# A change to a kernel

A Trainium2 kernel in raw Bass. Each change is traced through the code before it is run; then its result is given, and at the end why.

## The inputs

From the reference program:

~~~python
kernel_name = 'mk_flamingo_gated_d1_seqx_r2_90e205'
~~~

The reference program's inputs, by name, type and shape:

~~~text
x: float32 [4, 1024, 512]
ctx_1024: float32 [4, 1024, 512]
mask_Bx1xSxS2_ik1: int32 [4, 1, 1024, 1024]
g_xattn: float32 [1]
g_ffn: float32 [1]
L0_xattn_adj: float32 [1024, 1024]
L0_xattn_Wq: float32 [512, 512]
L0_xattn_bq: float32 [512]
L0_xattn_Wk: float32 [512, 512]
L0_xattn_bk: float32 [512]
L0_xattn_Wv: float32 [512, 512]
L0_xattn_bv: float32 [512]
L0_xattn_Wo: float32 [512, 512]
L0_xattn_bo: float32 [512]
L0_ffn_cn_w1: float32 [512, 512]
L0_ffn_cn_b1: float32 [512]
L0_ffn_cn_w2: float32 [512, 256]
L0_ffn_cn_b2: float32 [256]
L0_ffn_cn_w3: float32 [256, 128]
L0_ffn_cn_b3: float32 [128]
L0_ffn_cn_w4: float32 [128, 1]
L0_ffn_cn_b4: float32 [1]
L0_ffn_gc_w1: float32 [512, 256]
L0_ffn_gc_b1: float32 [256]
L0_ffn_gc_w2: float32 [256, 128]
L0_ffn_gc_b2: float32 [128]
L0_ffn_gc_w3: float32 [128, 1]
L0_ffn_gc_b3: float32 [1]
L0_ffn_adaptive_range: float32 [1]
~~~

## The kernel

This version passes the check below. Parts that the changes do not touch are left out, as marked.

~~~python
from contextlib import ExitStack
from dataclasses import dataclass
from typing import Any
import numpy as np
import concourse.bass as bass
from concourse import mybir
P = 128
F32 = mybir.dt.float32
F32R = mybir.dt.float32r
I32 = mybir.dt.int32
ALU = mybir.AluOpType
ACT = mybir.ActivationFunctionType
B, S, E, H = 4, 1024, 512, 16
D = E // H
TOK = B * S
ET = E // P
HPG = P // D
CH = 512
NCH = TOK // CH
TT = CH // P
# ... lines 21 to 28 left out
SB_FIRST, SB_END = 16512, 229344
SB_AM = SB_FIRST + 512
# ... lines 31 to 39 left out
def wait(eng, sem, value):
    if isinstance(value, int) and value <= 0:
        return
    eng.wait_ge(sem, value)
# ... lines 44 to 49 left out
        self.nc, self.offset, self.end = nc, offset, end
    def __call__(self, name, shape, dt=F32):
        size = 4 * int(np.prod(shape[1:]))
        at, self.offset = self.offset, self.offset + (size + 31) // 32 * 32
        assert self.offset <= self.end, (name, self.offset, self.end)
        return self.nc.alloc_sbuf_tensor_at(name, shape, dt, offset=at)
# ... lines 56 to 86 left out
def load_weighted(sp, w, n):
# ... lines 88 to 95 left out
    for h in range(HPG):
        row = h * (S // P) + half * TT
# ... lines 98 to 116 left out
    for part, tile in enumerate((w.hi, w.lo)):
        sp.dma_start(w.parts[part, g * P:(g + 1) * P, at:at + CH], tile[:]).then_inc(w.stored, 16)
def make_identity(pool, ident, filled, ready):
    pool.memset(ident[:], 0.0).then_inc(filled, 1)
    pool.wait_ge(filled, 1)
    pool.affine_select(out=ident[:], in_=ident[:], compare_op=ALU.not_equal, fill=1.0,
                       base=0, pattern=[[-1, P]], channel_multiplier=1).then_inc(ready, 1)
def three_pass(pe, acc, w_hi, w_lo, r_hi, r_lo, first, last):
    pe.matmul(acc, w_hi, r_hi, start=first, stop=False)
    pe.matmul(acc, w_lo, r_hi, start=False, stop=False)
    return pe.matmul(acc, w_hi, r_lo, start=False, stop=last)
def project_phase(nc, x, ctxT, WqT, bq, WkT, bk, WvT, bv, adj, mask, q_parts, k_parts, v_all, ident, am, k_first, q_first, v_first, stored, v_stored, small, g_xattn, g_ffn):
    with ExitStack() as ctx:
        low, outputs = Placer(nc, SB_Q1, SB_REST), Placer(nc, SB_REST, SB_REST + 24576)
        sb = Placer(nc, SB_REST + 24576, SB_SMALL)
        def sem(name):
            return ctx.enter_context(nc.semaphore(name))
        stage = sb("p_stage", [P, 2, ET, E])
        w_hi = low("p_w_hi", [P, 3, ET, E], F32R)
        w_lo = sb("p_w_lo", [P, 3, ET, E], F32R)
# ... lines 137 to 154 left out
        acc = ctx.enter_context(nc.psum_tensor("p_acc", [P, 4, CH], F32))
# ... lines 156 to 264 left out
        def _(pe):
# ... lines 266 to 274 left out
            def first_keys():
                pe.wait_ge(acc_read, 4)
                for t in range(ET):
                    pe.wait_ge(c_lo_ready, t + 1)
                    pe.wait_ge(w_lo_ready, t + 1)
                    for m in range(4):
                        ms = slice(m * P, (m + 1) * P)
# ... lines 282 to 320 left out
        def _(act):
# ... lines 322 to 338 left out
            def high_parts(c, n0, bias):
                for m in range(4):
                    wait(act, stored[m], 64 * c + (32 if n0 else 0))
                    act.wait_ge(acc_ready, NACC * c + n0 + m + 1)
                    act.activation(out_hi[:, m, :], acc[:, (n0 + m) % 4, :], ACT.Identity,
                                   bias=bias[:, m:m + 1]).then_inc(hi_ready, 1)
# ... lines 345 to 429 left out
def attention_phase(nc, x, adj, mask, small, small_arrays, bo, WoT, cn_w1, q_parts, k_parts, v_all, ident, am, k_first, q_first, v_first, stored, v_stored,
# ... lines 431 to 446 left out
    with ExitStack() as ctx:
        def sem(name):
            return ctx.enter_context(nc.semaphore(name))
# ... lines 450 to 456 left out
        sb = Placer(nc, SB_REST, SB_SMALL)
# ... lines 458 to 528 left out
        def _(sp):
# ... lines 530 to 533 left out
            def load_small():
                b1, b2, b3, b4, w4, gb1, gb2, gb3, gw3, adaptive_range = small_arrays
# ... lines 536 to 609 left out
        def _(pool):
# ... lines 611 to 636 left out
            def add_bias(c):
                if c == 0:
                    pool.wait_ge(bo_loaded, 16)
                    pool.tensor_tensor(gated_bo[:], gated_bo[:], small.gate_x[:].to_broadcast([P, E]), ALU.mult).then_inc(bo_ready, 1)
                    pool.wait_ge(bo_ready, 1)
                pool.wait_ge(st_loaded, 16 * (c + 1))
                pool.tensor_tensor(st_rows[:], st_rows[:], gated_bo[:].unsqueeze(1).to_broadcast([P, TT, E]), ALU.add).then_inc(bo_added, 1)
            def prepare_small():
# ... lines 645 to 647 left out
                pool.tensor_scalar(small.range_7[:], small.range_3[:], 0.7, 0.0, ALU.mult, ALU.add).then_inc(small_halved, 1)
# ... lines 649 to 652 left out
            def split_wo():
                pool.wait_ge(wo_loaded, 16)
                pool.wait_ge(am_built, KT * (B - 1))
                pool.tensor_scalar(wo_t[:], wo_raw[:], SPLITTER, 0.0, ALU.mult, ALU.add).then_inc(wo_step, 1)
                pool.wait_ge(wo_step, 1)
                pool.tensor_tensor(wo_d[:], wo_t[:], wo_raw[:], ALU.subtract).then_inc(wo_step, 1)
                pool.wait_ge(wo_step, 2)
                pool.tensor_tensor(wo_hi[:], wo_t[:], wo_d[:], ALU.subtract).then_inc(wo_step, 1)
                pool.wait_ge(wo_step, 3)
                pool.tensor_tensor(wo_lo[:], wo_raw[:], wo_hi[:].bitcast(F32), ALU.subtract).then_inc(wo_step, 1)
# ... lines 663 to 703 left out
        def _(pe):
            pe.sem_inc(rinvT_ps_ready, 1)
            def scores(p, r):
# ... lines 707 to 710 left out
                if r % UG == 0:
                    wait(pe, k_loaded[par], 48 * (p + par))
                if r % UB == 0:
                    wait(pe, q_loaded[qb], 48 * (2 * p + par + (qb > 0)))
                wait(pe, neg_ready, u - 1)
# ... lines 716 to 720 left out
            def transposes(p, r, half):
                u, _, _ = parts(p, r)
                if half == 0:
                    pe.wait_ge(prob_ready, u + 1)
                    wait(pe, tr_read[1], u - 1)
                else:
                    wait(pe, tr_read[0], u)
# ... lines 728 to 731 left out
            def weighted_values(p, r):
# ... lines 733 to 740 left out
                if t == 0:
                    wait(pe, o_ready, blk)
                    if prev % NQB == 0:
                        wait(pe, v_loaded[vpar], 16 * (p + vpar))
                    if r == UB or r == UB + UG:
                        wait(pe, rinvT_ready, 2 * p + r // UG)
# ... lines 747 to 784 left out
        def _(act):
            def read_transposes(p, r):
# ... lines 787 to 791 left out
                if r % UB == 0:
                    wait(act, pv_ready, (PAIR // UB) * p + r // UB - 1)
# ... lines 794 to 802 left out
            def weights(p, r):
# ... lines 804 to 809 left out
                for half in range(2):
                    wait(act, tr_ready[half], u - NPROB + 1)
# ... lines 812 to 830 left out
        def _(dve):
            dve.memset(rinv[:], 1.0).then_inc(rinv_filled, 1)
            dve.wait_ge(rinv_filled, 1)
            def read_transposes(p, r):
# ... lines 835 to 838 left out
                if r % UB == 0:
                    wait(dve, pv_ready, (PAIR // UB) * p + r // UB - 1)
# ... lines 841 to 843 left out
            def inverse_sums(G, par, first):
# ... lines 845 to 847 left out
                wait(dve, rinvT_ps_ready, G)
# ... lines 849 to 855 left out
            def negated(p, r):
                u, blk, G = parts(p, r)
                qb, qt = (r // UB) % NQB, r % 2
                first = isinstance(p, int) and p == 0
                if r % UB == 0:
                    dve.wait_ge(am_ready, blk + 1)
                wait(dve, prob_ready, u - 1)
                dve.wait_ge(sc_ready, u + 1)
                dve.tensor_tensor_reduce(out=neg[:, r % 2, :], in0=sc_ps[:, r % 2, :], in1=am[:, 2 * qb + qt, :],
                                         scale=-1.0, scalar=3.4e38, op0=ALU.add, op1=ALU.min,
                                         accum_out=row_min[:, r % 2:r % 2 + 1]).then_inc(neg_ready, 1)
                if r % UG == 3:
                    inverse_sums(G, 1 - r // UG, first and r < UG)
# ... lines 869 to 878 left out
            read_rinv(NG, False, tr_ps[0:UG, bank(NU, 0), 0:P])
def ffn_phase(nc, weighted, x_bo, x_bo_stored, small, ident, wo_hi, wo_lo, w1_raw, w1_loaded, X_hi, X_lo, X_loaded, x1, x_loaded,
              cn_w2, cn_w3, gc_w1, gc_w2, gate_rows, out):
# ... lines 882 to 888 stand in the diff
    with ExitStack() as ctx:
        low, staged, sb = Placer(nc, SB_V0, SB_K0), Placer(nc, SB_ST, SB_REST), Placer(nc, SB_REST, SB_SMALL)
        def ps(name, shape):
            return ctx.enter_context(nc.psum_tensor(name, shape, F32))
        def sem(name):
            return ctx.enter_context(nc.semaphore(name))
        w1_hi = sb("f_w1_hi", [P, 6, E], F32R)
        w1_lo = sb("f_w1_lo", [P, 6, E], F32R)
        w3 = sb("f_w3", [P, 2, F3])
        u_hi_at = [sb.offset, SB_K0]
        x_rows = [staged("f_x_rows0", [P, TT, E]), sb("f_x_rows1", [P, TT, E])]
# ... lines 900 to 907 stand in the diff
            return x1 if at_start(b) else x_rows
        w2 = low("f_w2", [P, ET, F2])
        xn = [sb(f"f_xn{j}", [P, TT, E]) for j in range(NJ)]
        A = [sb("f_A0", [P, ET, CH]), w1_raw]
        Bt = [sb(f"f_B{j}", [P, ET, CH]) for j in range(NJ)]
        u_at = [sb.offset + 4 * ET * CH * j for j in range(NJ)]
        u = [sb(f"f_u{j}", [P, ET, CH]) for j in range(NJ)]
        u_lo = [nc.alloc_sbuf_tensor_at(f"f_u_lo{j}", [P, ET, CH], F32R, offset=u_at[j]) for j in range(NJ)]
        h2 = [sb(f"f_h2_{j}", [P, 2, CH]) for j in range(NJ)]
# ... lines 917 to 926 stand in the diff
        neg_mean = sb("f_neg_mean", [P, TT])
        rstd = sb("f_rstd", [P, TT])
        shift = sb("f_shift", [P, TT])
# ... lines 930 to 935 left out
        base = sb("f_base", [P, 1])
        raw_cols = sb("f_raw_cols", [P, NJ, 2, TT])
        cols = sb("f_cols", [P, NJ, 2, TT])
# ... lines 939 to 942 left out
        acc = ps("f_acc", [P, 4, CH])
        tr = ps("f_tr", [P, 2, CH])
        z4 = ps("f_z4", [P, NJ, CH])
# ... lines 946 to 967 left out
        product_ready = sem("f_product_ready")
# ... lines 969 to 977 left out
        base_ready = sem("f_base_ready")
        mul_ready = sem("f_mul_ready")
        B_scaled = sem("f_B_scaled")
        u_ready = sem("f_u_ready")
        h1_ready = sem("f_h1_ready")
        u_lo_ready = sem("f_u_lo_ready")
        w2_hi_ready = sem("f_w2_hi_ready")
        w2_lo_ready = sem("f_w2_lo_ready")
        z2_ready = sem("f_z2_ready")
        h2_ready = sem("f_h2_ready")
        z3_ready = sem("f_z3_ready")
# ... lines 989 to 995 stand in the diff
        y_cols_step = sem("f_y_cols_step")
        twist_ready = sem("f_twist_ready")
        y_base = sem("f_y_base")
        y_ready = sem("f_y_ready")
        block = ctx.enter_context(nc.Block())
        def xT_bank(place):
            return (tr, z4)[place // 2][:, place % 2, :]
# ... lines 1003 to 1012 stand in the diff
        def rows(array, b, j):
            return array[ds(b * S + j * CH, CH), :].rearrange("(t p) e -> p t e", p=P)
        @block.sync
        def _(sp):
# ... lines 1017 to 1023 left out
            for tile, array in ((w2, cn_w2), (w3, cn_w3)):
                sp.dma_start(tile[:], array.rearrange("(t p) f -> p t f", p=P)).then_inc(w_loaded, 16)
            def batch(b, first, more):
                wait(sp, z4_ready, NJ * CYCLES * b)
                sp.dma_start(gw1, gc_w1.rearrange("(t p) f -> p t f", p=P)).then_inc(gw_loaded, 16)
                sp.dma_start(gw2, gc_w2.rearrange("(t p) f -> p t f", p=P)).then_inc(gw_loaded, 16)
                if first:
# ... lines 1031 to 1033 left out
                    sp.wait_ge(weighted.stored, 32 * 2 * B * GPB)
                else:
                    store_y(b - 1, 1)
# ... lines 1037 to 1049 stand in the diff
                        for kind in range(2):
                            sp.dma_start(raw_cols[:, j, kind], gate_rows[b, j, kind].rearrange("(s p) -> p s", p=P)).then_inc(cols_loaded[j], 16)
                store_y(b, 0)
            batches(sp, batch)
            for s in range(TT):
                sp.wait_ge(y_ready, TT * (NJ * B - 1) + s + 1)
                sp.dma_start(rows(out, B - 1, NJ - 1)[:, s], u[NJ - 1][:, s]).then_inc(y_stored[NJ - 1], 16)
            sp.wait_ge(y_stored[0], 16 * B)
# ... lines 1058 to 1068 stand in the diff
            pool.memset(minus_half[:], -0.5).then_inc(filled, 1)
            pool.wait_ge(filled, 1)
            pool.wait_ge(w1_loaded, 16)
            pool.tensor_tensor(A[0][:, 0:2, :], A[1][:, 2:4, :], A[1][:, 0:2, :], ALU.subtract).then_inc(w1_sums_ready, 1)
            pool.tensor_tensor(A[0][:, 2:4, :], A[1][:, 0:2, :], A[1][:, 2:4, :], ALU.add).then_inc(w1_sums_ready, 1)
            def split_pair(b, j, pair):
                k = NJ * b + j
                pool.wait_ge(pair_ready, 2 * k + pair + 1)
                pool.wait_ge(pair_hi_ready, 2 * k + pair + 1)
                pool.tensor_tensor(pair_lo[:, pair, :], pair_raw[:, pair, :], pair_hi[:, pair, :].bitcast(F32), ALU.subtract).then_inc(pair_lo_ready, 1)
            def inverse_std(b, j):
# ... lines 1080 to 1083 left out
                pool.tensor_tensor(shift[:], neg_mean[:], rstd[:], ALU.mult).then_inc(shift_ready, 1)
            def batch(b, first, more):
                inverse_std(b, 0)
                split_pair(b, 0, 0)
                split_pair(b, 0, 1)
# ... lines 1089 to 1099 stand in the diff
        @block.tensor
        def _(pe):
            def project(b, j, s):
# ... lines 1103 to 1105 left out
                for t in range(ET):
                    if s == 0 and t == 0:
                        pe.wait_ge(X_loaded[j], 32 * (b + 1))
                    last = three_pass(pe, acc[:, s, :], X_hi[j][:, t, s * P:(s + 1) * P], X_lo[j][:, t, s * P:(s + 1) * P],
                                      wo_hi[:, t, :], wo_lo[:, t, :], t == 0, t == ET - 1)
                last.then_inc(o_ready, 1)
            def transpose_x(b, j, pair):
                if pair == 0:
                    pe.wait_ge(xn_ready, NJ * b + j + 1)
                for place in (2 * pair, 2 * pair + 1):
                    t = ORDER[place]
                    wait(pe, xT_lo_ready, ET * (NJ * b + j) + place + 1 - ET)
# ... lines 1118 to 1120 left out
            def first_layer(b, j, m):
# ... lines 1122 to 1124 left out
                X, pair = (X_hi[j], X_lo[j]), (pair_hi, pair_lo)
                for bank, terms in enumerate((((X, 0, 4), (X, 1, 5)), ((X, 2, 2), (X, 3, 3)), ((pair, 0, 0),), ((pair, 1, 1),))):
# ... lines 1127 to 1132 left out
                    for i, (source, t, w) in enumerate(terms):
                        if m == 0 and bank < 2:
                            pe.wait_ge(xT_lo_ready, ET * k + ORDER.index(t) + 1)
                        elif m == 0:
                            pe.wait_ge(pair_lo_ready, 2 * k + t + 1)
                        last = three_pass(pe, acc[:, bank, :], w1_hi[:, w, cs], w1_lo[:, w, cs], source[0][:, t, :], source[1][:, t, :],
                                          i == 0, i == len(terms) - 1)
                    last.then_inc(product_ready, 1)
            def global_layer1(b, m):
                pe.wait_ge(gw_loaded, 32 * (b + 1))
                pe.wait_ge(total_ready, b + 1)
                for t in range(ET):
                    last = pe.matmul(z4[:, 1, m:m + 1], gw1[:, t, m * P:(m + 1) * P], total[:, t:t + 1], start=t == 0, stop=t == ET - 1)
                if m == 1:
                    last.then_inc(gz1_ready, 1)
            def global_layer2(b):
                pe.wait_ge(g1_ready, b + 1)
                for t in range(2):
                    last = pe.matmul(z4[:, 1, 2:3], gw2[:, t, :], g1[:, t:t + 1], start=t == 0, stop=t == 1)
                last.then_inc(gz2_ready, 1)
            def global_layer3(b):
                pe.wait_ge(g2_ready, b + 1)
                pe.matmul(z4[:, 1, 3:4], small.gw3[:], g2[:], start=True, stop=True).then_inc(gz3_ready, 1)
            def layer2(b, n, j, tiles):
                k = turn(b, n, j)
                if n == 0 and 0 in tiles:
                    if j == 0:
# ... lines 1160 to 1179 stand in the diff
                k = turn(b, n, j)
                for t in range(2):
                    pe.wait_ge(h2_ready, 2 * k + t + 1)
                    last = pe.matmul(tr[:, j, :], w3[:, t, :], h2[j][:, t, :], start=t == 0, stop=t == 1)
                last.then_inc(z3_ready, 1)
            def layer4(b, n, j):
                k = turn(b, n, j)
# ... lines 1187 to 1189 left out
                pe.matmul(z4[:, j, :], small.w4[:], h2[j][:, 0, :], start=True, stop=True).then_inc(z4_ready, 1)
            def layer4_columns(b, j):
                k = turn(b, CYCLES - 1, j)
                pe.wait_ge(h3_ready, k + 1)
                for s in range(TT):
                    last = pe.matmul(tr[:, j, s:s + 1], h2[j][:, 0, s * P:(s + 1) * P], small.w4_col[:], start=True, stop=True)
                last.then_inc(z4_ready, 1)
            def batch(b, first, more):
# ... lines 1198 to 1202 left out
                wait(pe, y_cols_step, 6 * NJ * b)
# ... lines 1204 to 1224 left out
                for k in range(NJ * CYCLES):
# ... lines 1226 to 1232 left out
                    if n < CYCLES - 1:
# ... lines 1234 to 1238 left out
        def _(act):
            act.wait_ge(w1_loaded, 16)
            act.activation(w1_hi[:, 0:2], A[1][:, 0:2], ACT.Copy).then_inc(w1_hi_ready, 1)
            act.wait_ge(w1_sums_ready, 2)
            act.activation(w1_hi[:, 2:4], A[0][:, 0:2], ACT.Copy).then_inc(w1_hi_ready, 1)
            act.activation(w1_hi[:, 4], A[0][:, 2], ACT.Copy, scale=-1.0).then_inc(w1_hi_ready, 1)
            act.activation(w1_hi[:, 5], A[0][:, 3], ACT.Copy).then_inc(w1_hi_ready, 1)
            def normalise(b, j):
                act.wait_ge(shift_ready, NJ * b + j + 1)
                for s in range(TT):
                    last = act.activation(xn[j][:, s, :], x1[j][:, s, :], ACT.Identity, scale=rstd[:, s:s + 1], bias=shift[:, s:s + 1])
                last.then_inc(xn_ready, 1)
            def split_x(b, j, pair):
                for place in (2 * pair, 2 * pair + 1):
                    t = ORDER[place]
# ... lines 1254 to 1261 stand in the diff
            def split_pair(b, j, pair):
# ... lines 1263 to 1268 stand in the diff
                n = ET * (NJ * b + j) + m
                for bank, target in enumerate((Bt, A)):
                    act.wait_ge(product_ready, 4 * n + bank + 1)
                    act.activation(target[j][:, m, :], acc[:, bank, :], ACT.Copy).then_inc(own_read, 1)
            def first_cycle_h1(b, j, m):
                if m == 0:
                    wait(act, y_stored[j], 16 * b)
                act.wait_ge(shared_read, 4 * (ET * (NJ * b + j) + m) + 4)
                act.activation(u_hi[j][:, m, :], A[j][:, m, :], ACT.Gelu, bias=small.b1[:, m:m + 1])
                act.activation(u[j][:, m, :], A[j][:, m, :], ACT.Gelu, bias=small.b1[:, m:m + 1]).then_inc(h1_ready, 1)
            def split_w2(b):
                act.wait_ge(product_ready, 4 * ET * (NJ * b + 1))
                if b == 0:
                    act.wait_ge(w_loaded, 32)
# ... lines 1283 to 1291 stand in the diff
                act.activation(h2[j][:, m, :], acc[:, 2 * j + m, :], ACT.Gelu, bias=small.b2[:, m:m + 1]).then_inc(h2_ready, 1)
            def h3_all(b, n, j):
                act.wait_ge(z3_ready, turn(b, n, j) + 1)
# ... lines 1295 to 1301 stand in the diff
            def twist(b, j, s):
                act.wait_ge(y_cols_step, 6 * (NJ * b + j) + 6)
                for t in range(ET):
                    source, kind = ((2, 1), (3, 2), (0, 2), (1, 1))[t]
                    last = act.activation(Bt[j][:, s, t * P:(t + 1) * P], xn[j][:, s, source * P:(source + 1) * P], ACT.Copy, scale=y_cols[:, j, kind, s:s + 1])
                last.then_inc(twist_ready, 1)
            def batch(b, first, more):
# ... lines 1309 to 1339 left out
                act.activation(g2[:], z4[:, 1, 2:3], ACT.Gelu, bias=small.gb2[:]).then_inc(g2_ready, 1)
                first_cycle_h1(b, 1, 3)
                for k in range(NJ * CYCLES):
                    n, j = k // NJ, k % NJ
                    between = k > 0 and (k - 1) // NJ < CYCLES - 1
                    other = (b, (k - 1) // NJ + 1, (k - 1) % NJ)
                    h2_half(b, n, j, 0)
                    h2_half(b, n, j, 1)
                    if k == 0:
                        act.wait_ge(gz3_ready, b + 1)
                        act.activation(g_tanh[:], z4[:, 1, 3:4], ACT.Tanh, scale=0.5, bias=small.half_gb3[:]).then_inc(g3_ready, 1)
                    if between:
                        h1(*other, 0)
                    h3_all(b, n, j)
                    if between:
                        h1(*other, 1)
                    if n < CYCLES - 1:
                        gate(b, n, j)
                    else:
                        gate_columns(b, j)
# ... lines 1360 to 1365 stand in the diff
        @block.vector
        def _(dve):
            def prepare_weights():
                dve.wait_ge(w1_loaded, 16)
                w, w_sums = A[1], A[0]
                dve.wait_ge(w1_hi_ready, 1)
                dve.tensor_tensor(w1_lo[:, 0:2], w[:, 0:2], w1_hi[:, 0:2].bitcast(F32), ALU.subtract).then_inc(w1_lo_ready, 1)
                dve.wait_ge(w1_hi_ready, 4)
                dve.tensor_tensor(w1_lo[:, 2:4], w_sums[:, 0:2], w1_hi[:, 2:4].bitcast(F32), ALU.subtract)
                dve.scalar_tensor_tensor(w1_lo[:, 4], w_sums[:, 2], -1.0, w1_hi[:, 4].bitcast(F32), ALU.mult, ALU.subtract)
                dve.tensor_tensor(w1_lo[:, 5], w_sums[:, 3], w1_hi[:, 5].bitcast(F32), ALU.subtract).then_inc(w1_lo_ready, 1)
            def residual(b, j, s):
# ... lines 1378 to 1381 left out
                dve.scalar_tensor_tensor(x1[j][:, s, :], acc[:, s, :], small.gate_x[:], x_before(b)[j][:, s, :], ALU.mult, ALU.add).then_inc(x1_ready, 1)
# ... lines 1383 to 1386 left out
            def mean_var(b, j):
# ... lines 1388 to 1393 left out
                dve.tensor_scalar(var_eps[:], mv[:, :, 1], EPS, None, ALU.add).then_inc(var_ready, 1)
                dve.tensor_scalar(neg_mean[:], mv[:, :, 0], -1.0, None, ALU.mult).then_inc(var_ready, 1)
            def split_x(b, j, pair):
                k = NJ * b + j
                for place in (2 * pair, 2 * pair + 1):
                    t = ORDER[place]
                    dve.wait_ge(xT_hi_ready, ET * k + place + 1)
                    if place == 2 * pair:
                        dve.wait_ge(pair_copied, 2 * k + pair + 1)
                    else:
                        dve.tensor_tensor(pair_raw[:, pair, :], pair_raw[:, pair, :], xT_bank(place), ALU.add).then_inc(pair_ready, 1)
                    dve.tensor_tensor(X_lo[j][:, t, :], xT_bank(place), X_hi[j][:, t, :].bitcast(F32), ALU.subtract).then_inc(xT_lo_ready, 1)
            def add_shared(b, j, m):
                n = ET * (NJ * b + j) + m
                for step, (target, op) in enumerate(((Bt, ALU.add), (A, ALU.add), (Bt, ALU.subtract), (A, ALU.add))):
# ... lines 1409 to 1412 left out
                    dve.wait_ge(product_ready, 4 * n + 3 + step // 2)
                    dve.tensor_tensor(target[j][:, m, :], target[j][:, m, :], acc[:, 2 + step // 2, :], op).then_inc(shared_read, 1)
            def split_w2(b):
                dve.wait_ge(w2_hi_ready, b + 1)
                dve.tensor_tensor(w2_lo[:], w2[:], w2_hi[:].bitcast(F32), ALU.subtract).then_inc(w2_lo_ready, 1)
# ... lines 1418 to 1470 stand in the diff
                dve.wait_ge(y_cols_step, done + 2)
                dve.tensor_tensor(y_cols[:, j, 0], al, cross_be, ALU.subtract).then_inc(y_cols_step, 1)
                dve.wait_ge(y_cols_step, done + 3)
                dve.tensor_tensor(y_cols[:, j, 1], be, cross_al, ALU.add).then_inc(y_cols_step, 1)
                dve.scalar_tensor_tensor(y_cols[:, j, 2], cross_al, -1.0, be, ALU.mult, ALU.subtract).then_inc(y_cols_step, 1)
                dve.wait_ge(y_cols_step, done + 6)
            def finish_base(b, j, s):
                dve.scalar_tensor_tensor(u[j][:, s, :], xn[j][:, s, :], y_cols[:, j, 0, s:s + 1], x1[j][:, s, :], ALU.mult, ALU.add).then_inc(y_base, 1)
            def finish(b, j, s):
                k = TT * (NJ * b + j) + s
                finish_base(b, j, s)
                dve.wait_ge(y_base, k + 1)
                for t in range(ET):
                    source, kind = ((2, 1), (3, 2), (0, 2), (1, 1))[t]
                    last = dve.scalar_tensor_tensor(u[j][:, s, t * P:(t + 1) * P], xn[j][:, s, source * P:(source + 1) * P], y_cols[:, j, kind, s:s + 1],
# ... lines 1486 to 1492 stand in the diff
                def finish_before(s):
                    if not first:
                        finish(b - 1, 1, s)
# ... lines 1496 to 1502 left out
                if first:
# ... lines 1504 to 1519 left out
                dve.tensor_tensor(total[:], sums[:, 0, :], sums[:, 1, :], ALU.add).then_inc(total_ready, 1)
# ... lines 1521 to 1525 left out
                split_u(b, 0, 0)
                add_shared(b, 1, 3)
                split_u(b, 0, 1)
                dve.wait_ge(g3_ready, b + 1)
# ... lines 1530 to 1546 stand in the diff
            for s in range(2, TT):
                finish_base(B - 1, 1, s)
                finish_add(B - 1, 1, s - 1)
            finish_add(B - 1, 1, TT - 1)
INPUTS = ("x", "ctxT", "mask", "adj", "WqT", "bq", "WkT", "bk", "WvT", "g_xattn", "g_ffn", "bv", "WoT", "bo", "cn_w1", "cn_b1", "cn_w2",
          "cn_b2", "cn_w3", "cn_b3", "cn_w4", "cn_b4", "gc_w1", "gc_b1", "gc_w2", "gc_b2", "gc_w3", "gc_b3", "adaptive_range")
def gated_block(nc, x, ctxT, mask, adj, WqT, bq, WkT, bk, WvT, g_xattn, g_ffn, bv, WoT, bo, cn_w1, cn_b1, cn_w2, cn_b2, cn_w3, cn_b3,
                cn_w4, cn_b4, gc_w1, gc_b1, gc_w2, gc_b2, gc_w3, gc_b3, adaptive_range, out):
    def scratch(name, shape):
        return nc.dram_tensor(name, shape, F32, kind="Internal").ap()
# ... lines 1557 to 1564 left out
    def at(offset, name, shape, dt=F32):
        return nc.alloc_sbuf_tensor_at(name, shape, dt, offset=offset)
    ident = at(SB_FIRST, "ident", [P, P])
    am = at(SB_AM, "am", [P, S // P, S])
# ... lines 1569 to 1581 left out
    small = Small(**{name: place(f"small_{name}", [P, width]) for name, width in columns.items()})
    with ExitStack() as ctx:
        def sem(name):
            return ctx.enter_context(nc.semaphore(name))
# ... lines 1586 to 1617 left out
~~~

## The check

Each version is built for the chip and then run in the instruction-level simulator with its race detector on. The run must end, and the outputs must be finite and agree with the reference within bounds. A version can fail by a data race, a semaphore race, a deadlock, NaN or inf, wrong values, a read of memory that it has not written, or a refusal by the build. The simulator fills memory that was never written with NaN and refuses most reads of bytes that still belong to an earlier tile.

## Change 1, to the kernel above

~~~diff
--- before.py
+++ after.py
@@ -882,7 +882,7 @@
     NJ = S // CH
     F2, F3 = E // 2, E // 4
     CYCLES = 3
-    SPLIT = 1
+    SPLIT = (0, 2)
     GPB = H // HPG
     LATE = 2 * (B * GPB - 2)
     ORDER = (0, 2, 1, 3)
@@ -900,8 +900,11 @@
         u_hi = [nc.alloc_sbuf_tensor_at(f"f_u_hi{j}", [P, ET, CH], F32R, offset=u_hi_at[j]) for j in range(NJ)]
         w2_hi = nc.alloc_sbuf_tensor_at("f_w2_hi", [P, ET, F2], F32R, offset=SB_K0 + 8192)
         w2_lo = nc.alloc_sbuf_tensor_at("f_w2_lo", [P, ET, F2], F32R, offset=SB_K0 + 12288)
+        w2_kept = [nc.alloc_sbuf_tensor_at(f"f_w2_kept{part}", [P, ET, F2], F32R, offset=sb.offset + 4096 * part) for part in range(2)]
         pair_hi = sb("f_pair_hi", [P, 2, CH], F32R)
         pair_lo = sb("f_pair_lo", [P, 2, CH], F32R)
+        h1_second = [nc.alloc_sbuf_tensor_at(f"f_h1_second{j}", [P, ET, CH], F32, offset=SB_AM + 8192 * j) for j in range(NJ)]
+        u_hi_third = [nc.alloc_sbuf_tensor_at(f"f_u_hi_third{j}", [P, ET, CH], F32R, offset=SB_AM + 8192 * j) for j in range(NJ)]
         def at_start(b):
             return isinstance(b, int) and b == 0
         def x_before(b):
@@ -917,10 +920,9 @@
         gw1 = h2[0][:].rearrange("p m (t f) -> p (m t) f", f=F2)
         gw2 = h2[1][:, 0, 0:2 * F3].rearrange("p (t f) -> p t f", f=F3)
         coef = sb("f_coef", [P, NJ, CH])
-        alpha = sb("f_alpha", [P, NJ, CH])
         beta = sb("f_beta", [P, NJ, CH])
-        pair_raw = alpha
-        cross = sb("f_cross", [P, CH])
+        pair_raw = sb("f_pair_raw", [P, 2, CH])
+        sb.offset += 4 * CH
         stats = sb("f_stats", [P, TT, 6])
         mv = sb("f_mv", [P, TT, 2])
         var_eps = sb("f_var_eps", [P, TT])
@@ -989,7 +991,11 @@
         h3_ready = sem("f_h3_ready")
         z4_ready = sem("f_z4_ready")
         t_ready = sem("f_t_ready")
-        coef_step = sem("f_coef_step")
+        tanh_ready = sem("f_tanh_ready")
+        twist_step = sem("f_twist_step")
+        turned_ready = sem("f_turned_ready")
+        w2_kept_loaded = sem("f_w2_kept_loaded")
+        cols_step = sem("f_cols_step")
         cols_ready = sem("f_cols_ready")
         rows_stored = sem("f_rows_stored")
         cols_loaded = [sem(f"f_cols_loaded{j}") for j in range(NJ)]
@@ -1003,10 +1009,7 @@
         def turn(b, n, j):
             return (CYCLES * b + n) * NJ + j
         def turn_split(b, n, j):
-            return (SPLIT * b + n) * NJ + j
-        def coef_steps(b, n, j):
-            per_cycle = (1, 4)
-            return NJ * sum(per_cycle) * b + NJ * sum(per_cycle[:n]) + per_cycle[n] * (j + 1)
+            return (len(SPLIT) * b + SPLIT.index(n)) * NJ + j
         def batches(eng, body):
             for b in range(B):
                 body(b, b == 0, b < B - 1)
@@ -1037,13 +1040,13 @@
                 if more:
                     for j in range(NJ):
                         if j == 1:
-                            sp.wait_ge(z2_ready, 2 * turn(b, SPLIT - 1, 0) + 2)
+                            sp.wait_ge(z2_ready, 2 * turn(b, 0, 0) + 2)
                         elif not first:
                             sp.wait_ge(x1_ready, TT * (NJ * b + 1))
                         load_x(b + 1, j)
                 for j in range(NJ):
-                    sp.wait_ge(coef_step, coef_steps(b, 1, j))
-                    for kind, row in enumerate((alpha, beta)):
+                    sp.wait_ge(t_ready, turn(b, 1, j) + 1)
+                    for kind, row in enumerate((beta, coef)):
                         sp.dma_start(gate_rows[b, j, kind:kind + 1], row[0:1, j, :]).then_inc(rows_stored, 16)
                     sp.wait_ge(rows_stored, 32 * (NJ * b + j + 1))
                     with nc.allow_non_contiguous_dma(reason="one row becomes four columns"):
@@ -1058,11 +1061,17 @@
             sp.wait_ge(y_stored[1], 16 * (B - 1 + TT))
         @block.gpsimd
         def _(pool):
+            def keep_w2(b):
+                pool.wait_ge(product_ready, 4 * ET * NJ * (b + 1))
+                pool.wait_ge(w2_lo_ready, b + 1)
+                for kept, tile in zip(w2_kept, (w2_hi, w2_lo)):
+                    pool.dma_start(kept[:], tile[:]).then_inc(w2_kept_loaded, 16)
             def load_attention(b, j, part):
                 if j == 0:
-                    pool.wait_ge(z2_ready, 2 * turn(b - 1, SPLIT - 1, 1) + 2)
+                    pool.wait_ge(z2_ready, 2 * turn(b - 1, 0, 1) + 2)
+                    pool.wait_ge(w2_kept_loaded, 32 * b)
                 else:
-                    pool.wait_ge(product_ready, 4 * ET * (NJ * (b - 1) + j + 1))
+                    pool.wait_ge(z2_ready, 2 * turn(b - 1, CYCLES - 1, 1) + 2)
                 pool.wait_ge(weighted.stored, 32 * 2 * GPB * (b + 1))
                 src = weighted.parts[part, :, b * S + j * CH:b * S + (j + 1) * CH].rearrange("(t p) s -> p t s", p=P)
                 pool.dma_start((X_hi, X_lo)[part][j][:], src).then_inc(X_loaded[j], 16)
@@ -1089,11 +1098,12 @@
                 inverse_std(b, 1)
                 split_pair(b, 1, 0)
                 split_pair(b, 1, 1)
+                keep_w2(b)
                 if first:
                     for n in range(LATE, 2 * B * GPB):
                         split_weighted(pool, weighted, n)
                 if more:
-                    for j in (1, 0):
+                    for j in range(NJ):
                         for part in range(2):
                             load_attention(b + 1, j, part)
             batches(pool, batch)
@@ -1160,20 +1170,24 @@
                         pe.wait_ge(own_read, 2 * ET * NJ * (b + 1))
                     else:
                         pe.wait_ge(shared_read, 4 * ET * NJ * (b + 1))
+                if n in SPLIT:
+                    pe.wait_ge(w2_lo_ready, b + 1)
+                    if n:
+                        pe.wait_ge(w2_kept_loaded, 32 * (b + 1))
+                w_hi, w_lo = w2_kept if n else (w2_hi, w2_lo)
+                high = u_hi_third[j] if n else u_hi[j]
                 for t in tiles:
-                    if n < SPLIT:
-                        pe.wait_ge(w2_lo_ready, b + 1)
+                    if n in SPLIT:
                         pe.wait_ge(u_lo_ready, ET * turn_split(b, n, j) + t + 1)
-                        for m in range(2):
-                            ms = slice(m * P, (m + 1) * P)
-                            last = three_pass(pe, acc[:, 2 * j + m, :], w2_hi[:, t, ms], w2_lo[:, t, ms], u_hi[j][:, t, :], u_lo[j][:, t, :],
+                    else:
+                        pe.wait_ge(h1_ready, ET * k + t + 1)
+                    for m in range(2):
+                        ms = slice(m * P, (m + 1) * P)
+                        if n in SPLIT:
+                            last = three_pass(pe, acc[:, 2 * j + m, :], w_hi[:, t, ms], w_lo[:, t, ms], high[:, t, :], u_lo[j][:, t, :],
                                               t == 0, t == ET - 1)
-                            if t == ET - 1:
-                                last.then_inc(z2_ready, 1)
-                        continue
-                    pe.wait_ge(h1_ready, ET * k + t + 1)
-                    for m in range(2):
-                        last = pe.matmul(acc[:, 2 * j + m, :], w2[:, t, m * P:(m + 1) * P], u[j][:, t, :], start=t == 0, stop=t == ET - 1)
+                        else:
+                            last = pe.matmul(acc[:, 2 * j + m, :], w2[:, t, ms], h1_second[j][:, t, :], start=t == 0, stop=t == ET - 1)
                         if t == ET - 1:
                             last.then_inc(z2_ready, 1)
             def layer3(b, n, j):
@@ -1254,8 +1268,6 @@
                     act.wait_ge(xT_ready, ET * (NJ * b + j) + place + 1)
                     act.activation(X_hi[j][:, t, :], xT_bank(place), ACT.Copy, accum_out=sums[:, j, t:t + 1]).then_inc(xT_hi_ready, 1)
                     if place == 2 * pair:
-                        if pair == 0 and j == 0:
-                            wait(act, rows_stored, 32 * NJ * b)
                         if j:
                             act.wait_ge(pair_lo_ready, 2 * (NJ * b + j))
                         act.activation(pair_raw[:, pair, :], xT_bank(place), ACT.Copy).then_inc(pair_copied, 1)
@@ -1263,6 +1275,8 @@
                 k = NJ * b + j
                 if pair == 0:
                     wait(act, product_ready, 4 * ET * k)
+                    if j == 0:
+                        wait(act, z2_ready, 2 * NJ * CYCLES * b)
                 act.wait_ge(pair_ready, 2 * k + pair + 1)
                 act.activation(pair_hi[:, pair, :], pair_raw[:, pair, :], ACT.Copy).then_inc(pair_hi_ready, 1)
             def read_own(b, j, m):
@@ -1283,9 +1297,15 @@
                 act.activation(w2_hi[:], w2[:], ACT.Copy).then_inc(w2_hi_ready, 1)
             def h1(b, n, j, m):
                 k = ((CYCLES - 1) * b + n - 1) * NJ + j
+                if n == 1:
+                    act.wait_ge(product_ready, 4 * ET * NJ * (b + 1))
+                elif m == 0:
+                    act.wait_ge(z2_ready, 2 * turn(b, 1, j) + 2)
                 act.wait_ge(u_ready, ET * k + m + 1)
-                if n < SPLIT:
-                    act.activation(u_hi[j][:, m, :], u[j][:, m, :], ACT.Gelu, bias=small.b1[:, m:m + 1])
+                if n == 1:
+                    act.activation(h1_second[j][:, m, :], u[j][:, m, :], ACT.Gelu, bias=small.b1[:, m:m + 1]).then_inc(h1_ready, 1)
+                    return
+                act.activation(u_hi_third[j][:, m, :], u[j][:, m, :], ACT.Gelu, bias=small.b1[:, m:m + 1])
                 act.activation(u[j][:, m, :], u[j][:, m, :], ACT.Gelu, bias=small.b1[:, m:m + 1]).then_inc(h1_ready, 1)
             def h2_half(b, n, j, m):
                 act.wait_ge(z2_ready, 2 * turn(b, n, j) + m + 1)
@@ -1295,7 +1315,12 @@
                 act.activation(h2[j][:, 0, :], tr[:, j, :], ACT.Gelu, bias=small.b3[:]).then_inc(h3_ready, 1)
             def gate(b, n, j):
                 act.wait_ge(z4_ready, turn(b, n, j) + 1)
-                act.activation(coef[:, j, :], z4[:, j, :], ACT.Tanh, scale=0.5, bias=small.half_b4[:]).then_inc(t_ready, 1)
+                if n == 0:
+                    wait(act, rows_stored, 32 * NJ * b)
+                act.activation(coef[:, j, :], z4[:, j, :], ACT.Tanh, scale=0.5, bias=small.half_b4[:]).then_inc(tanh_ready, 1)
+                act.wait_ge(base_ready, b + 1)
+                act.wait_ge(tanh_ready, NJ * ((CYCLES - 1) * b + n) + j + 1)
+                act.activation((beta if n == 0 else coef)[:, j, :], coef[:, j, :], ACT.Identity, scale=small.range_3[:], bias=base[:]).then_inc(t_ready, 1)
             def gate_columns(b, j):
                 act.wait_ge(z4_ready, turn(b, CYCLES - 1, j) + 1)
                 act.activation(t_cols[:, j, :], tr[:, j, 0:TT], ACT.Tanh, scale=0.5, bias=small.half_b4[:]).then_inc(t_ready, 1)
@@ -1360,6 +1385,9 @@
                     if between:
                         h1(*other, 2)
                         h1(*other, 3)
+                    if n == CYCLES - 1 and j == 0:
+                        twist(b, 0, 2)
+                        twist(b, 0, 3)
             batches(act, batch)
             for s in range(1, TT):
                 twist(B - 1, NJ - 1, s)
@@ -1418,53 +1446,59 @@
             def split_u(b, n, j):
                 for m in range(ET):
                     dve.wait_ge(h1_ready, ET * turn(b, n, j) + m + 1)
-                    dve.tensor_tensor(u_lo[j][:, m, :], u[j][:, m, :], u_hi[j][:, m, :].bitcast(F32), ALU.subtract).then_inc(u_lo_ready, 1)
-            def coefficients(b, n, j):
-                al, be, c = alpha[:, j, :], beta[:, j, :], coef[:, j, :]
-                done = coef_steps(b, n, j) - (1, 4)[n]
-                dve.wait_ge(t_ready, turn(b, n, j) + 1)
-                if n == 0:
-                    if j == 0:
-                        dve.wait_ge(base_ready, b + 1)
-                    dve.tensor_scalar(be, c, small.range_3[:], base[:], ALU.mult, ALU.add).then_inc(coef_step, 1)
-                    return
-                dve.tensor_scalar(c, c, small.range_3[:], base[:], ALU.mult, ALU.add).then_inc(coef_step, 1)
-                dve.wait_ge(coef_step, done + 1)
-                dve.tensor_tensor(cross[:], c, be, ALU.mult).then_inc(coef_step, 1)
-                dve.tensor_tensor(be, be, c, ALU.add).then_inc(coef_step, 1)
-                dve.wait_ge(coef_step, done + 2)
-                dve.tensor_scalar(al, cross[:], -1.0, 1.0, ALU.mult, ALU.add).then_inc(coef_step, 1)
-            def mix(b, n, j):
-                k = ET * (((CYCLES - 1) * b + n - 1) * NJ + j)
-                dve.wait_ge(coef_step, coef_steps(b, n - 1, j))
-                def multiply(m):
-                    if n == 1:
-                        dve.tensor_tensor(u[j][:, m, :], Bt[j][:, m, :], beta[:, j, :], ALU.mult).then_inc(mul_ready, 1)
-                    else:
-                        dve.tensor_tensor(u[j][:, m, :], A[j][:, m, :], alpha[:, j, :], ALU.mult).then_inc(mul_ready, 1)
-                        dve.tensor_tensor(Bt[j][:, m, :], Bt[j][:, m, :], beta[:, j, :], ALU.mult).then_inc(B_scaled, 1)
+                    dve.tensor_tensor(u_lo[j][:, m, :], u[j][:, m, :], (u_hi_third if n else u_hi)[j][:, m, :].bitcast(F32), ALU.subtract).then_inc(u_lo_ready, 1)
+            def in_turn(first, second):
+                first(0)
+                for m in range(1, ET):
+                    first(m)
+                    second(m - 1)
+                second(ET - 1)
+            def second_cycle(b, j):
+                k = ET * (NJ * b + j)
+                dve.wait_ge(t_ready, turn(b, 0, j) + 1)
+                def scale(m):
+                    dve.tensor_tensor(u[j][:, m, :], Bt[j][:, m, :], beta[:, j, :], ALU.mult).then_inc(mul_ready, 1)
                 def add(m):
                     dve.wait_ge(mul_ready, k + m + 1)
-                    if n == 2:
-                        dve.wait_ge(B_scaled, ET * (NJ * b + j) + m + 1)
-                    other = A if n == 1 else Bt
-                    dve.tensor_tensor(u[j][:, m, :], u[j][:, m, :], other[j][:, m, :], ALU.add).then_inc(u_ready, 1)
-                multiply(0)
-                for m in range(1, ET):
-                    multiply(m)
-                    add(m - 1)
-                add(ET - 1)
+                    dve.tensor_tensor(u[j][:, m, :], u[j][:, m, :], A[j][:, m, :], ALU.add).then_inc(u_ready, 1)
+                in_turn(scale, add)
+            def turned(b, j, tiles):
+                k = ET * (NJ * b + j)
+                dve.wait_ge(u_ready, ET * ((CYCLES - 1) * b * NJ + j + 1))
+                for m in tiles:
+                    dve.tensor_tensor(A[j][:, m, :], A[j][:, m, :], beta[:, j, :], ALU.mult).then_inc(twist_step, 1)
+                    if m > tiles[0]:
+                        subtract(j, m - 1, k)
+                subtract(j, tiles[-1], k)
+            def subtract(j, m, k):
+                dve.wait_ge(twist_step, k + m + 1)
+                dve.tensor_tensor(Bt[j][:, m, :], Bt[j][:, m, :], A[j][:, m, :], ALU.subtract).then_inc(turned_ready, 1)
+            def third_cycle(b, j):
+                k = ET * (NJ * b + j)
+                dve.wait_ge(t_ready, turn(b, 1, j) + 1)
+                dve.wait_ge(turned_ready, k + ET)
+                def scale(m):
+                    dve.tensor_tensor(Bt[j][:, m, :], Bt[j][:, m, :], coef[:, j, :], ALU.mult).then_inc(B_scaled, 1)
+                def add(m):
+                    dve.wait_ge(B_scaled, k + m + 1)
+                    dve.tensor_tensor(u[j][:, m, :], u[j][:, m, :], Bt[j][:, m, :], ALU.add).then_inc(u_ready, 1)
+                in_turn(scale, add)
             def gated_columns(b, j):
                 k = NJ * b + j
+                be, c, al, both = raw_cols[:, j, 0], raw_cols[:, j, 1], cols[:, j, 0], cols[:, j, 1]
                 dve.wait_ge(cols_loaded[j], 32 * (b + 1))
-                dve.tensor_scalar(cols[:, j], raw_cols[:, j], small.gate_f[:], None, ALU.mult).then_inc(cols_ready, 1)
+                dve.scalar_tensor_tensor(al, be, -1.0, c, ALU.mult, ALU.mult).then_inc(cols_step, 1)
+                dve.tensor_tensor(both, be, c, ALU.add).then_inc(cols_step, 1)
+                dve.wait_ge(cols_step, 2 * k + 2)
+                dve.tensor_scalar(al, al, 1.0, small.gate_f[:], ALU.add, ALU.mult).then_inc(cols_ready, 1)
+                dve.tensor_scalar(both, both, small.gate_f[:], None, ALU.mult).then_inc(cols_ready, 1)
             def y_columns(b, j):
                 k = NJ * b + j
                 done = 6 * k
                 al, be, c, cross_al, cross_be = cols[:, j, 0], cols[:, j, 1], c_cols[:, j], cross_cols[:, j, 0], cross_cols[:, j, 1]
                 dve.wait_ge(t_ready, turn(b, CYCLES - 1, j) + 1)
                 dve.tensor_scalar(c, t_cols[:, j], small.range_3[:], base[:], ALU.mult, ALU.add).then_inc(y_cols_step, 1)
-                dve.wait_ge(cols_ready, k + 1)
+                dve.wait_ge(cols_ready, 2 * k + 2)
                 dve.wait_ge(y_cols_step, done + 1)
                 dve.tensor_tensor(cross_be, c, be, ALU.mult).then_inc(y_cols_step, 1)
                 dve.tensor_tensor(cross_al, c, al, ALU.mult).then_inc(y_cols_step, 1)
@@ -1486,7 +1520,7 @@
                                                     u[j][:, s, t * P:(t + 1) * P], ALU.mult, ALU.add)
                 last.then_inc(y_ready, 1)
             def finish_add(b, j, s):
-                dve.wait_ge(twist_ready, s)
+                dve.wait_ge(twist_ready, 2 * (b + 1) + s if j else 2 * b + s - 1)
                 dve.wait_ge(y_base, TT * (NJ * b + j) + s + 1)
                 dve.tensor_tensor(u[j][:, s, :], u[j][:, s, :], Bt[j][:, s, :], ALU.add).then_inc(y_ready, 1)
             def batch(b, first, more):
@@ -1530,17 +1564,28 @@
                 dve.tensor_scalar(base[:], g_tanh[:], small.range_7[:], BASE_COUPLING, ALU.mult, ALU.add).then_inc(base_ready, 1)
                 for k in range(NJ * CYCLES):
                     n, j = k // NJ, k % NJ
-                    if n < CYCLES - 1:
-                        coefficients(b, n, j)
-                        mix(b, n + 1, j)
-                        if n + 1 < SPLIT:
-                            split_u(b, n + 1, j)
+                    if n == 0:
+                        second_cycle(b, j)
+                        turned(b, 0, ((0, 1, 2), (3,))[j])
+                        if j:
+                            turned(b, 1, (0, 1))
+                    elif n == 1:
+                        third_cycle(b, j)
+                        if j == 0:
+                            turned(b, 1, (2,))
+                        split_u(b, 2, j)
+                        if j == 0:
+                            turned(b, 1, (3,))
                     else:
                         gated_columns(b, j)
                         y_columns(b, j)
                         if j == 0:
-                            for s in range(TT):
-                                finish(b, 0, s)
+                            finish(b, 0, 0)
+                            finish(b, 0, 1)
+                            finish_base(b, 0, 2)
+                            finish_base(b, 0, 3)
+                            finish_add(b, 0, 2)
+                            finish_add(b, 0, 3)
             batches(dve, batch)
             finish(B - 1, 1, 0)
             finish_base(B - 1, 1, 1)
~~~

### Trace

1. Hunks in order.
- `SPLIT = (0, 2)`: cycles 0 and 2 use split operands.
- `w2_kept` (2 × 4096 bytes) is placed over `pair_hi`/`pair_lo`. `h1_second` and `u_hi_third` share SB_AM + 8192·j.
- `alpha` and `cross` go; `pair_raw` gets its own tile, plus a 2048-byte gap.
- Semaphores: `coef_step` goes; `tanh_ready`, `twist_step`, `turned_ready`, `w2_kept_loaded`, `cols_step` come.
- `turn_split` is re-indexed and `coef_steps` removed.
- sp: the rows stored become `beta` and `coef`, after `t_ready`.
- pool: `keep_w2` is added, and `load_attention` has new waits and a new j order.
- PE: `layer2` selects its operands by cycle.
- ACT: `split_x`, `split_pair`, `h1`, `gate` change; `twist(b, 0, 2)` and `twist(b, 0, 3)` are added.
- DVE: `split_u`, `second_cycle`, `turned`, `third_cycle`, `gated_columns`, `finish_add` and the loop order change.

2. Space. Removed: `alpha` 2·512·4 = 4096 and `cross` 2048. Added: `pair_raw` 4096 and `sb.offset += 4 * CH` = 2048. The total is unchanged. The other new tensors are overlays at fixed offsets.

3. Algebra. Before, cycle 2 was A(1 − c0c1) + B(c0 + c1). Now `second_cycle` leaves u = B·c0 + A; `turned` makes A·c0 and then B − A·c0; `third_cycle` multiplies by c1 and adds u. The sum is the same. It requires u to survive cycle 1: `h1` with n == 1 writes `h1_second` and returns, so u is intact.

4. `w2_kept` over the pair tiles. Does the copy destroy live pair data? `pool.wait_ge(product_ready, 4 * ET * NJ * (b + 1))` is 32 for b=0, that is, every product of both j. PE has then read all pair tiles. The next write of `pair_hi` waits for `z2_ready` 12·b, every layer-2 turn of the batch before; PE passed `w2_kept_loaded` before its n=2 turns. `pair_lo` follows `pair_hi_ready`. Ordered both ways.

5. The copy is F32R to F32R. The Trainium skill's DMA page says a float32r destination always casts, and that casts belong to GpSimd's queue. `pool.dma_start(kept[:], tile[:])` is on that queue. Both transfers share one semaphore, but the wait is for the full 32, and the next pair comes a batch later. Legal.

6. Overwriting `w2_hi`/`w2_lo`. `u_hi[1]` is at SB_K0 and the w2 tiles at +8192 and +12288. The placement of `X_hi`/`X_lo` is left out. The waits fit X[0] there: its load waits for `z2_ready` of turn(b−1, 0, 1) and `w2_kept_loaded` 32·b. With argument 1 that is 32, batch 0's copy, and cycle 0 of both j has finished. PE then reads `w2_kept` for n=2.

7. SB_AM overlay. `h1` n=1 waits for all 32·(b+1) products, and X[1]'s load waits for z2 of turn(b−1, 2, 1). These fit X[1] lying there. The exact placement is left out; no printed line contradicts it. Between `h1_second[j]` and `u_hi_third[j]`: n=2, m=0 waits for `2 * turn(b, 1, j) + 2`, so PE has finished that h1_second. DVE's read of `u_hi_third` ends before `u_lo_ready`, hence before the z2 that guards the next load.

8. Counts for `u_lo`. `turn_split` gives 0, 1, 2, 3 for (0,0), (0,1), (2,0), (2,1), then 4 for the next batch. DVE calls `split_u` in that order. `h1_ready` still rises 4 per turn, 24 per batch, as every branch of `h1` and the first-cycle function increments once per m.

9. `gate`. `tanh_ready` expects 1, 2, 3, 4 in batch 0 and 5 first in batch 1; ACT's gates run in that order. Could waiting for `base_ready` hang? DVE raises it after `g3_ready`, which ACT raises at k=0 before `gate(b,0,0)`. DVE's preceding `split_u(b,0,1)` needs only the first-cycle h1, issued before ACT's loop. No cycle. `t_ready` is k+1 in turn order.

10. Reuse of `beta` and `coef`. Gate n=0 waits for `rows_stored` 64·b before overwriting; the row DMAs of the previous batch total 64. DVE's last reads precede the third-cycle `u_ready`, which ACT has waited on in `h1`. The old `rows_stored` wait in `split_x` protected alpha, and pair_raw no longer shares it. Is the earlier pair_raw read by pool still ordered? ACT waited for all products in `h1` n=1, and PE waited for `pair_lo_ready` before them. Yes.

11. DVE counts, batch 0. `second_cycle(0)`: mul 1..4, u_ready 4. `turned(b,0,(0,1,2))` needs u_ready 4; twist_step reaches 3, turned_ready 3. `second_cycle(1)`: u_ready 8. `turned(0,(3,))`: both 4. `turned(1,(0,1))` waits 8; both 6. `third_cycle(0)` waits turned_ready 4, B_scaled 1..4, u_ready 12. `turned(1,(2,))`: 7. `split_u(2,0)`. `turned(1,(3,))`: 8. `third_cycle(1)` waits 8. In batch 1 the u_ready threshold for j=0 is 4·(4+1) = 20; 16 is carried in. Agrees.

12. Hazards in those updates. A is changed only after `u_ready`, so the second-cycle adds have read it; ACT's Gelu reads of A precede `t_ready`. Multiply to subtract waits on twist_step; in `third_cycle` scale to add waits on B_scaled. Adding into u while ACT reads it for `h1` n=1? `t_ready` for (1,j) follows those activations on ACT and z2 behind them. Closed.

13. Does `split_u(b,2,0)` block DVE for ever? It needs ACT's h1(2,0,0..3) at k=3, interleaved with h3 and gate of (1,1). Those need h1(1,1), fed by `second_cycle(1)`, already done. PE's tile order is left out, but each u_lo tile follows its h1 tile with no other blocker on DVE. Pool's `keep_w2` waits for batch b's products, which nothing later on pool feeds; in batch 0 the late `split_weighted` merely starts later, and sp issued the w2 and gw loads before blocking on it.

14. Columns. raw 0 is c0, raw 1 is c1; al = −c0c1, both = c0+c1; then (al+1)·gate and both·gate. `cols_step` 2k+2 guards the read; `cols_ready` gains 2, matched by `2 * k + 2`. The scalars are an immediate and a [P,1] pointer, which the vector page allows.

15. Twists. At k=4 ACT does all h1(2,1) before `twist(b, 0, 2)`, so DVE can finish `split_u(2,1)`, then `y_columns(b,0)` to 6(2b)+6. `finish_add` waits 2b+1 and 2b+2 for s=2, 3. At the end j=1 waits 8+s, with 8 carried and 1..3 added. For j=0 in batch 0, `y_base` reaches 4 before the adds, and y_ready keeps row order. Bt[0] is free: ACT saw every third-cycle `u_ready`. The next batch's `read_own` follows products that need DVE's later `xT_lo_ready`.

16. Weighing. No printed line gives a failure. The riskiest new access is `u_hi_third`/`h1_second` over SB_AM, guarded by `product_ready` 32·(b+1) before and the z2 wait in `load_attention` after; the placement of X[1] and of its neighbours there is the remaining uncertainty. The w2 copy is closed by `w2_kept_loaded`. The forecast is that the version passes.

Verdict before the run: it passes the check (chance of passing: 82 in 100).

### Result

The version passed the check. It also gave the right result on a Trainium2 chip.

## Why change 1 passed

A near version read memory that it had not written, or went out of bounds:

~~~text
RuntimeError: Attempt to read data for sbuf tensor a_o_1275 (id: 74) accessed memory that's potentially conflicting with
  - f_minus_half_18623 (line 55, 
~~~

From that version to this one:

~~~diff
--- before.py
+++ after.py
@@ -923,4 +923,5 @@
         beta = sb("f_beta", [P, NJ, CH])
         pair_raw = sb("f_pair_raw", [P, 2, CH])
+        sb.offset += 4 * CH
         stats = sb("f_stats", [P, TT, 6])
         mv = sb("f_mv", [P, TT, 2])
~~~

The near version broke at the address of the small tiles behind `pair_raw`. Both phases place tiles with `Placer(nc, SB_REST, SB_SMALL)`, so FFN tiles share bytes with attention tiles, and a small FFN tile is safe only where the attention tile beneath it is no longer needed. The change drops `alpha` (4096 bytes) and `cross` (2048) and adds `pair_raw` (4096). `sb.offset += 4 * CH` adds the missing 2048, so `stats` and the tiles after it keep the addresses they had in the passing kernel.

Without that line everything placed after `pair_raw` slides down 2048 bytes. The near version's message names the pair: a read of `a_o` met memory claimed by `f_minus_half`. Pool writes that tile with `pool.memset(minus_half[:], -0.5)` before its first printed wait for `w1_loaded`, and the attention phase still read `a_o`. The allocations of both tiles are left out, so the overlapping bytes cannot be recounted; the message is the evidence for the overlap.

The deciding rule comes from the code's fixed placement and the message: bytes of an earlier tile may be claimed only after the last read of what that tile holds. The arithmetic of the new cycles is equal: c1(B − A·c0) + B·c0 + A = A(1 − c0·c1) + B(c0 + c1).

The trace in hindsight. The forecast was right. Step 2 came nearest to the deciding point: it recounted 4096 + 2048 removed and 4096 + 2048 added, but used the sum for space only and did not say that the gap keeps the addresses of `stats` and the later tiles. Step 16 ranked the SB_AM overlay as riskiest, while the near version's run broke at the gap. Steps 6 and 7 rested on the left-out placement of `X_hi` and `X_lo`, and step 13 on the left-out PE tile order; the simulator pass settles those doubts for the simulated run, and the chip run gave the right result as well.

To carry over. When tiles are removed from a sequential placer whose region an earlier phase also uses, check that every later tile keeps its address, or that the tile now beneath it has had its last read; an equal byte total is not only a space check.
